# A change to a kernel

A Trainium2 kernel in raw Bass. Each change is traced through the code before it is run; then its result is given, and at the end why.

## The inputs

From the reference program:

~~~python
kernel_name = 'mk_macaron_d1_jaxref_r4_f9b17d'
~~~

The reference program's inputs, by name, type and shape:

~~~text
L0_attn_x: float32 [4, 512, 512]
L0_attn_Wq: float32 [2048, 512]
L0_attn_Wk: float32 [2048, 512]
L0_attn_Wv: float32 [2048, 512]
L0_attn_Wa: float32 [2048, 512]
L0_attn_ba: float32 [2048]
L0_attn_Wb: float32 [16, 512]
L0_attn_bb: float32 [16]
L0_attn_qconv_w: float32 [2048, 4]
L0_attn_qconv_b: float32 [2048]
L0_attn_kconv_w: float32 [2048, 4]
L0_attn_kconv_b: float32 [2048]
L0_attn_vconv_w: float32 [2048, 4]
L0_attn_vconv_b: float32 [2048]
L0_attn_Wg: float32 [2048, 512]
L0_attn_Wo: float32 [512, 2048]
L0_attn_ln_w: float32 [128]
L0_attn_ln_b: float32 [128]
L0_ffn_lut: float32 [16]
L0_ffn_gate_idx: int32 [1376, 512]
L0_ffn_up_idx: int32 [1376, 512]
L0_ffn_down_idx: int32 [512, 1376]
~~~

## The kernel

This version passes the check below. Parts that the changes do not touch are left out, as marked.

~~~python
from contextlib import ExitStack
import concourse.bass as bass
from concourse import mybir
F32 = mybir.dt.float32
BF16 = mybir.dt.bfloat16
I32 = mybir.dt.int32
ALU = mybir.AluOpType
ACT = mybir.ActivationFunctionType
AX = mybir.AxisListType
P = 128
B, T, HID = 4, 512, 512
TOK = B * T
H, D, K = 16, 128, 4
C = H * D
N = B * H
INTER, LUT = 1376, 16
KH = HID // P
OT = (INTER + P - 1) // P
OLAST = INTER - (OT - 1) * P
BLK = 512
NBLK = TOK // BLK
TT = BLK // P
EPS = 1e-5
S2 = 1.0 / D
CH = 16
SUP = 32
CPS = SUP // CH
NCH = T // CH
DH = 64
NP = N * D // DH
KW = 6 * CH
# ... lines 32 to 40 left out
class Steps:
    def __init__(self, sem, per, turn):
        self.sem, self.per, self.turn, self.n = sem, per, turn, 0
    def mark(self, ins):
        ins.then_inc(self.sem, 1)
        self.n += 1
        return self.n
    def wait(self, eng, n):
        eng.wait_ge(self.sem, self.turn * self.per + n)
    def end(self):
        assert self.n == self.per, (self.n, self.per)
class Space:
    def __init__(self, nc, ctx, tag):
        self.nc, self.ctx, self.tag = nc, ctx, tag
    def sb(self, name, shape, dt=F32):
        return self.ctx.enter_context(self.nc.sbuf_tensor(f"{self.tag}_{name}", shape, dt))
# ... lines 57 to 59 left out
    def sem(self, name):
        return self.ctx.enter_context(self.nc.semaphore(f"{self.tag}_{name}"))
    def sems(self, name, n):
        return [self.sem(f"{name}{j}") for j in range(n)]
def identity_step(pool, ident, sem):
    pool.memset(ident[:, :], 0.0).then_inc(sem, 1)
    pool.wait_ge(sem, 1)
    pool.affine_select(out=ident[:, :], in_=ident[:, :], compare_op=ALU.not_equal, fill=1.0, base=0,
                       pattern=[[-1, P]], channel_multiplier=1).then_inc(sem, 1)
def dequantise(nc, wg, wu, wd, lut, gate_idx, up_idx, down_idx, wg_d, wu_d, wd_d):
    with ExitStack() as ctx:
# ... lines 71 to 109 left out
        def _(act):
            for n, (m, src, dst) in enumerate(pieces):
# ... lines 112 to 117 left out
                act.activation(idxb[n % 2][:, 0:w], src, ACT.Copy).then_inc(cast_done, 1)
        @block.vector
        def _(dve):
            dve.wait_ge(lut_in, 16)
            for n, (m, src, dst) in enumerate(pieces):
                w = src.shape[1]
                dve.wait_ge(cast_done, n + 1)
                for k in range(LUT):
# ... lines 126 to 128 left out
                    if k == 0:
                        dve.tensor_scalar(dst, hot[0][:, 0:w], lut_sb[:, 0:1], None, ALU.mult).then_inc(acc_done, 1)
                    else:
                        dve.wait_ge(acc_done, LUT * n + k)
                        dve.scalar_tensor_tensor(dst, hot[k % 2][:, 0:w], lut_sb[:, k:k + 1], dst,
                                                 ALU.mult, ALU.add).then_inc(acc_done, 1)
def ffn(nc, tag, wg, wu, wd, src, dst, load=None):
    with ExitStack() as ctx:
        s_ = Space(nc, ctx, tag)
# ... lines 138 to 140 left out
        xnT = s_.sb("xnT", [P, KH, BLK])
        hT = s_.sb("hT", [P, OT, BLK])
        sil = [s_.sb(f"sil{j}", [P, BLK]) for j in range(2)]
        st = s_.sb("st", [P, TT, 6])
        mv = s_.sb("mv", [P, TT, 2])
        ve = s_.sb("ve", [P, TT])
        half = s_.sb("half", [P, TT])
        rstd = s_.sb("rstd", [P, TT])
        hold = s_.sb("hold", [P, 1])
        ident = s_.sb("ident", [P, P])
        tp = s_.ps("tp", 2)
        pg = s_.ps("pg", 2)
# ... lines 153 to 160 stand in the diff
        rstd_done = s_.sem("rstd_done")
        xn_done = s_.sem("xn_done")
        tp_done = s_.sem("tp_done")
        tp_free = s_.sem("tp_free")
        gate_done = s_.sem("gate_done")
# ... lines 166 to 169 left out
        y_done = s_.sem("y_done")
        xv = src.rearrange("(b t p) h -> b p t h", t=TT, p=P)
        yv = dst.rearrange("(b t p) h -> b p t h", t=TT, p=P)
# ... lines 173 to 175 left out
        def _(sp):
            if load:
                for w, d in load:
                    sp.dma_start(w[:, :, :], d).then_inc(w_in, 16)
            with sp.Fori(0, NBLK // 2) as i:
                for u in range(2):
                    sp.wait_ge(y_out[u], i * 16)
# ... lines 183 to 191 stand in the diff
                    pool.tensor_tensor(rstd[:, :], ve[:, :], half[:, :], ALU.pow).then_inc(rstd_done, 1)
                    pool.wait_ge(y_done, (i * 2 + u + 1) * TT)
                    pool.dma_start(yv[i * 2 + u], y[u][:, :, :]).then_inc(y_out[u], 16)
            for u in range(2):
                pool.wait_ge(y_out[u], 16 * NBLK // 2)
        @block.tensor
# ... lines 198 to 204 stand in the diff
                for u in range(2):
                    blk = i * 2 + u
                    pe.wait_ge(xn_done, (blk + 1) * TT)
                    for k in range(KH):
                        pe.wait_ge(tp_free, blk * KH + k + 1)
                        for t in range(TT):
                            last = pe.transpose(tp[k % 2][:, t * P:(t + 1) * P], xn[:, t, k * P:(k + 1) * P], ident[:, :])
                        last.then_inc(tp_done, 1)
                    pe.wait_ge(tp_free, blk * KH + KH + BANKS)
                    for o in range(OT):
# ... lines 215 to 217 left out
                        for k in range(KH):
                            last = pe.matmul(pg[bank][0:m, :], wg[:, k, o * P:o * P + m], xnT[:, k, :],
                                             start=(k == 0), stop=(k == KH - 1))
                        last.then_inc(gate_done, 1)
                        for k in range(KH):
                            last = pe.matmul(pu[bank][0:m, :], wu[:, k, o * P:o * P + m], xnT[:, k, :],
                                             start=(k == 0), stop=(k == KH - 1))
                        last.then_inc(up_done, 1)
                    pe.wait_ge(h_done, blk * OT + OT + BANKS)
                    for t in range(TT):
                        if t >= 2:
                            pe.wait_ge(y_done, blk * TT + t - 1)
                        else:
                            pe.wait_ge(y_done, blk * TT)
                        for o in range(OT):
                            m = P if o < OT - 1 else OLAST
                            last = pe.matmul(po[t % 2][:, :], hT[0:m, o, t * P:(t + 1) * P], wd[0:m, o, :],
                                             start=(o == 0), stop=(o == OT - 1))
                        last.then_inc(o_done, 1)
# ... lines 237 to 251 left out
        def _(dve):
            with dve.Fori(0, NBLK // 2) as i:
                for u in range(2):
# ... lines 255 to 268 left out
                    for t in range(TT):
                        dve.tensor_scalar(xn[:, t, :], x[u][:, t, :], mv[:, t, 0:1], rstd[:, t:t + 1],
                                          ALU.subtract, ALU.mult).then_inc(xn_done, 1)
                    for o in range(OT):
# ... lines 273 to 277 left out
                        dve.tensor_tensor(hT[0:m, o, :], sil[bank][0:m, :], pu[bank][0:m, :], ALU.mult).then_inc(h_done, 1)
                    for t in range(TT):
                        dve.wait_ge(o_done, blk * TT + t + 1)
                        dve.wait_ge(y_out[u], i * 16)
                        dve.scalar_tensor_tensor(y[u][:, t, :], po[t % 2][:, :], 0.5, x[u][:, t, :],
                                                 ALU.mult, ALU.add).then_inc(y_done, 1)
def decays(nc, x1, xnT_d, a_d, beta_d, Wa, ba, Wb, bb):
    with ExitStack() as ctx:
        s_ = Space(nc, ctx, "dc")
        x = [s_.sb(f"x{j}", [P, TT, HID]) for j in range(2)]
        xn = s_.sb("xn", [P, TT, HID])
        xnT = s_.sb("xnT", [P, KH, TOK])
        st = s_.sb("st", [P, TT, 6])
        mv = s_.sb("mv", [P, TT, 2])
        ve = s_.sb("ve", [P, TT])
        half = s_.sb("half", [P, TT])
        rstd = s_.sb("rstd", [P, TT])
        ident = s_.sb("ident", [P, P])
        wa = [s_.sb(f"wa{j}", [P, KH, BLK]) for j in range(2)]
        wb = s_.sb("wb", [P, KH, 2 * H])
        bab = s_.sb("bab", [P, C])
        bbc = s_.sb("bbc", [2 * H, 1])
        RA = 4
        sa = [s_.sb(f"sa{j}", [P, BLK]) for j in range(RA)]
# ... lines 302 to 309 stand in the diff
        stats = s_.sem("stats")
        rstd_done = s_.sem("rstd_done")
        xn_done = s_.sem("xn_done")
        tp_done = s_.sem("tp_done")
        tp_free = s_.sem("tp_free")
# ... lines 315 to 321 left out
        sig_done = s_.sem("sig_done")
        a_out = s_.sems("a_out", RA)
        xv = x1.rearrange("(b t p) h -> b p t h", t=TT, p=P)
        wav = Wa.rearrange("(k p) c -> p k c", p=P)
        NT = TOK // P
        CB = C // BLK
        block = ctx.enter_context(nc.Block())
        @block.sync
        def _(sp):
            sp.dma_start(x[0][:, :, :], xv[0]).then_inc(x_in[0], 16)
            sp.dma_start(x[1][:, :, :], xv[1]).then_inc(x_in[1], 16)
            sp.dma_start(wb[:, :, :], Wb.rearrange("(k p) c -> p k c", p=P)).then_inc(w_in, 16)
            sp.dma_start(bab[:, :], ba.rearrange("(o c) -> o c", o=1).broadcast_to([P, C])).then_inc(w_in, 16)
            sp.dma_start(bbc[:, :], bb.rearrange("(c o) -> c o", o=1)).then_inc(w_in, 16)
            for u in range(2):
                sp.dma_start(wa[u][:, :, :], wav[:, :, u * BLK:(u + 1) * BLK]).then_inc(wa_in[u], 16)
            for blk in range(2, NBLK):
                sp.wait_ge(xn_done, (blk - 1) * TT)
                sp.dma_start(x[blk % 2][:, :, :], xv[blk]).then_inc(x_in[blk % 2], 16)
            sp.wait_ge(tp_free, NBLK * KH + 2)
            sp.dma_start(xnT_d, xnT[:, :, :]).then_inc(xnT_out, 16)
            sp.wait_ge(nbeta_done, B)
            bv = beta_d.rearrange("(b q) c t -> q b c t", b=B)
            for b in range(B):
                sp.dma_start(bv[:, b, :, 0:T], be[:, b]).then_inc(beta_out, 16)
            for cb in range(CB):
# ... lines 348 to 351 left out
                with sp.Fori(0, NT // RA) as j:
                    for r in range(RA):
                        sp.wait_ge(sig_done, j * RA + (cb * NT + r + 1))
                        sp.dma_start(a_d[r * P:(r + 1) * P, j, cb * BLK:(cb + 1) * BLK], sa[r][:, :])\
                          .then_inc(a_out[r], 16)
            sp.wait_ge(xnT_out, 16)
            sp.wait_ge(beta_out, 16 * B)
            for r in range(RA):
# ... lines 360 to 368 stand in the diff
        @block.tensor
# ... lines 370 to 376 stand in the diff
                    pe.wait_ge(tp_free, blk * KH + k + 1)
                    for t in range(TT):
                        last = pe.transpose(tp[k % 2][:, t * P:(t + 1) * P], xn[:, t, k * P:(k + 1) * P], ident[:, :])
                    last.then_inc(tp_done, 1)
            pe.wait_ge(tp_free, NBLK * KH + 2)
            pe.wait_ge(w_in, 48)
            for b in range(B):
                if b >= 2:
                    pe.wait_ge(beta_done, b - 1)
                for k in range(KH):
                    last = pe.matmul(tp[b % 2][0:2 * H, :], wb[:, k, :], xnT[:, k, b * T:(b + 1) * T],
                                     start=(k == 0), stop=(k == KH - 1))
                last.then_inc(b_done, 1)
            with pe.Fori(0, CB // 2) as i:
                for u in range(2):
                    pe.wait_ge(wa_in[u], (i + 1) * 16)
                    for t in range(NT):
                        n = (i * 2 + u) * NT + t
                        pe.wait_ge(sum_done, n + 1)
                        for k in range(KH):
                            last = pe.matmul(pa[t % 4][:, :], xnT[:, k, t * P:(t + 1) * P], wa[u][:, k, :],
                                             start=(k == 0), stop=(k == KH - 1))
                        last.then_inc(pa_done, 1)
        @block.scalar
        def _(act):
            for blk in range(NBLK):
                for k in range(KH):
                    act.wait_ge(tp_done, blk * KH + k + 1)
                    act.activation(xnT[:, k, blk * BLK:(blk + 1) * BLK], tp[k % 2][:, :], ACT.Copy).then_inc(tp_free, 1)
            act.wait_ge(w_in, 48)
            for b in range(B):
                act.wait_ge(b_done, b + 1)
                act.activation(be[:, b, 0, :], tp[b % 2][0:2 * H, :], ACT.Sigmoid, bias=bbc[:, 0:1]).then_inc(beta_done, 1)
# ... lines 410 to 417 left out
        def _(dve):
            for blk in range(NBLK):
# ... lines 420 to 423 left out
                steps.wait(dve, n)
                for t in range(TT):
                    m = steps.mark(dve.bn_aggr(mv[:, t, :], st[:, t, :]))
                steps.wait(dve, m)
                steps.mark(dve.tensor_scalar(ve[:, :], mv[:, :, 1], EPS, None, ALU.add))
                steps.end()
                dve.wait_ge(rstd_done, blk + 1)
                if blk:
                    dve.wait_ge(tp_done, blk * KH)
                for t in range(TT):
                    dve.tensor_scalar(xn[:, t, :], x[blk % 2][:, t, :], mv[:, t, 0:1], rstd[:, t:t + 1],
                                      ALU.subtract, ALU.mult).then_inc(xn_done, 1)
            dve.wait_ge(w_in, 48)
            for cb in range(CB):
                with dve.Fori(0, NT // RA) as j:
                    for r in range(RA):
                        dve.wait_ge(pa_done, j * RA + (cb * NT + r + 1))
                        dve.wait_ge(a_out[r], (j + cb * (NT // RA)) * 16)
                        dve.tensor_tensor(sa[r][:, :], pa[r][:, :], bab[:, cb * BLK:(cb + 1) * BLK], ALU.add)\
                           .then_inc(sum_done, 1)
def heads(nc, xnT_d, kq_d, kt_d, v_d, Wqkv, conv):
    with ExitStack() as ctx:
        s_ = Space(nc, ctx, "hd")
        xnT = s_.sb("xnT", [P, KH, TOK])
# ... lines 448 to 450 left out
        ident = s_.sb("ident", [P, P])
        R = 4
        yr = [s_.sb(f"y{j}", [P, T]) for j in range(R)]
        kq = [[s_.sb(f"kq{u}{b}", [P, T, 2]) for b in range(B)] for u in range(2)]
        vr = [s_.sb(f"v{b}", [P, T]) for b in range(B)]
        tr = [s_.sb(f"t{j}", [P, TT, P]) for j in range(B)]
        kp = [s_.sb(f"kp{j}", [P, 3, TT, P], BF16) for j in range(B)]
# ... lines 458 to 464 stand in the diff
        cwh_done = s_.sem("cwh_done")
        proj_done = s_.sem("proj_done")
        conv_open = s_.sem("conv_open")
        taps = s_.sem("taps")
        conv_done = s_.sem("conv_done")
# ... lines 470 to 476 left out
        kq_out = [s_.sems(f"kq_out{u}", B) for u in range(2)]
        v_out = s_.sems("v_out", B)
        k_out = s_.sems("k_out", B)
# ... lines 480 to 497 left out
        def _(sp):
            for b in range(B):
                sp.dma_start(xnT[:, :, b * T:(b + 1) * T], xnT_d[:, :, b * T:(b + 1) * T]).then_inc(x_in, 16)
            with sp.Fori(0, H // 2) as i:
                for n in range(NU + LAG_EV):
                    if n < NU and UNITS[n][1] == 2:
                        u, m, b = UNITS[n]
                        sp.wait_ge(silu_done, i * NU + n + 1)
                        sp.dma_start(kq_d[:, b * H + i * 2 + u, 0:T, :], kq[u][b][:, :, :]).then_inc(kq_out[u][b], 16)
                    if n - LAG_K3 in nth and UNITS[n - LAG_K3][1] == 0:
                        u, m, b = UNITS[n - LAG_K3]
                        sp.wait_ge(k3_done, i * NKV + u * B + b + 1)
                        for part in range(3):
                            dst = kt_d[part, 0:T, b, :].rearrange("(t p) (i c) -> i p t c", p=P, c=2 * D)[i]
                            sp.dma_start(dst[:, :, u * D:(u + 1) * D], kp[b][:, part, :, :]).then_inc(k_out[b], 16)
            for b in range(B):
                for u in range(2):
                    sp.wait_ge(kq_out[u][b], 16 * (H // 2))
# ... lines 516 to 522 stand in the diff
                    pool.wait_ge(proj_done, i * NU)
                    pool.dma_start(w[u][:, :, :, :], Wqkv[i * 2 + u]).then_inc(w_in[u], 16)
                for u in range(2):
                    for b in range(B):
                        pool.wait_ge(v_free, i * NKV + u * B + b + 1)
                        dst = v_d[0:T, b, :].rearrange("(t p) (h c) -> h p t c", p=P, c=D)
                        pool.dma_start(dst[i * 2 + u], tr[b][:, :, :]).then_inc(v_out[b], 16)
            for b in range(B):
                pool.wait_ge(v_out[b], 16 * H)
# ... lines 532 to 538 stand in the diff
                    u, m, b = UNITS[n]
                    if m == 0 and b == 0:
                        pe.wait_ge(w_in[u], (i + 1) * 16)
                    pe.wait_ge(conv_done, i * NU + n + 1)
                    for k in range(KH):
                        last = pe.matmul(pp[n % R][:, :], w[u][:, m, k, :], xnT[:, k, b * T:(b + 1) * T],
                                         start=(k == 0), stop=(k == KH - 1))
                    last.then_inc(proj_done, 1)
                    if n - LAG_TR in nth:
# ... lines 548 to 550 left out
                        for t in range(TT):
                            last = pe.transpose(pt[j % 2][:, t * P:(t + 1) * P],
                                                result(n - LAG_TR)[:, t * P:(t + 1) * P], ident[:, :])
                        last.then_inc(tr_done, 1)
        @block.scalar
        def _(act):
# ... lines 557 to 565 left out
            with act.Fori(0, H // 2) as i:
                for n in range(NU):
                    u, m, b = UNITS[n]
                    if m == 0 and b == 0:
                        act.wait_ge(conv_done, i * NU + R)
                        act.activation(cwh[u][:, :, :], cw[:, bass.ds(i * 2 + u, 1), :, :].rearrange("p o m k -> p (o m) k"),
                                       ACT.Copy).then_inc(cwh_done, 1)
# ... lines 573 to 596 left out
        def _(dve):
            with dve.Fori(0, H // 2) as i:
                for n in range(NU):
# ... lines 600 to 602 left out
                    for j in range(1, K):
                        ins = dve.scalar_tensor_tensor(y[:, j:T], p[:, 0:T - j], cwh[u][:, m, K - 1 - j:K - j],
# ... lines 605 to 620 left out
def scan(nc, kq_d, kt_d, v_d, a_d, beta_d, g_d, z_d, w_d, o_d):
    with ExitStack() as ctx:
        s_ = Space(nc, ctx, "sc")
# ... lines 624 to 633 left out
        g2 = [s_.sb(f"g2{j}", [P, CH + 1, 2, CH]) for j in range(2)]
        z = s_.sb("z", [P, CH, 2, DH])
        zq = s_.sb("zq", [P, CH, DH])
        base = s_.sb("base", [P, CH, DH])
        pk = s_.sb("pk", [P, CH, DH])
        hist = s_.sb("hist", [P, CH * (CH + 1) // 2, DH])
# ... lines 640 to 653 left out
        kq_in = s_.sems("kq_in", 2)
        kt_in = s_.sem("kt_in")
        a_in = s_.sems("a_in", 2)
        g2_in = s_.sems("g2_in", 2)
        g_done = s_.sem("g_done")
        gs_done = s_.sem("gs_done")
        gs_out = s_.sems("gs_out", 2)
        z_done = s_.sem("z_done")
        zs_done = s_.sem("zs_done")
        z_out = s_.sems("z_out", 4)
        z_in = s_.sem("z_in")
        w_out = s_.sems("w_out", 3)
# ... lines 666 to 669 left out
        o_out = s_.sem("o_out")
        step = s_.sem("step")
        w_in = s_.sem("w_in")
# ... lines 673 to 676 left out
        S_dec = s_.sem("S_dec")
        S_done = s_.sem("S_done")
        LOOP = 8
        TURNS = NCH // LOOP
        GB = N * SUP // SBLK
# ... lines 682 to 691 stand in the diff
        ov_d = o_d.rearrange("t b (q d) -> (b q) t d", d=DH)
        block = ctx.enter_context(nc.Block())
        def load_chunk(sp, u, t0):
            sp.dma_start(av[u][:, :, :], av_d[:, bass.ds(t0, CH), :]).then_inc(a_in[u], 16)
            sp.dma_start(vv[u][:, :, :], vv_d[:, bass.ds(t0, CH), :]).then_inc(a_in[u], 16)
            sp.dma_start(bt[u][:, :, :], beta_d[:, :, bass.ds(t0, CH)]).then_inc(a_in[u], 16)
        def load_kt(sp, t0):
            for r, parts in STACK:
                for part in range(parts):
                    lo = r + part * CH
                    sp.dma_start(kt[lo:lo + CH, :, :].rearrange("s n d -> s (n d)"),
                                 kt_d[part, bass.ds(t0, CH)].rearrange("t b c -> t (b c)")).then_inc(kt_in, 16)
        def load_g(sp, u, par, j):
            for half in range(2):
                for q in range(2):
                    src = gdv[par, j * CH:(j + 1) * CH, q, :, j * CH:(j + 1) * CH].rearrange("t n s -> n t s")
                    dst = g2[u][half:P:2, q:q + CH, 1 - q, :]
                    sp.dma_start(dst, src).then_inc(g2_in[u], 16)
        @block.sync
        def _(sp):
            sp.dma_start(kq[0][:, :, :, :], kq_d[:, :, 0:SUP, :]).then_inc(kq_in[0], 16)
            load_chunk(sp, 0, 0)
            sp.dma_start(kq_d[:, :, T:T + SUP, :], kq_d[:, :, 0:SUP, :]).then_inc(pad_done, 16)
            for d in (a_d, v_d):
                sp.dma_start(d[T:T + CH], d[0:CH]).then_inc(pad_done, 16)
            sp.dma_start(beta_d[:, :, T:T + CH], beta_d[:, :, 0:CH]).then_inc(pad_done, 16)
# ... lines 718 to 725 left out
            with sp.Fori(0, TURNS) as i:
                for cc in range(LOOP):
# ... lines 728 to 745 left out
                    if j == CPS - 1:
# ... lines 747 to 752 left out
                        for m in range(2):
                            sp.wait_ge(gs_out[m], (i * SPT + cc // CPS + 2) * (16 * GB // 2))
                        load_g(sp, nu, (cc // CPS + 1) % 2, 0)
                    for part in range(3):
                        if part < 2:
                            sp.wait_ge(wp_done, c * 2 + (part + 1))
                        else:
                            sp.wait_ge(step, c * STEP + (W_END + 2))
                        sp.dma_start(w_d[part * CH:(part + 1) * CH, :].rearrange("s (p d) -> p s d", d=DH),
                                     wp[:, part, :, :]).then_inc(w_out[part], 16)
                    for part, (r, copies) in enumerate(STACK):
                        sp.wait_ge(w_out[part], c * 16 + 16)
                        for lo in range(r, r + copies * CH, CH):
                            sp.dma_start(wt[lo:lo + CH, :, :].rearrange("s n d -> s (n d)"),
                                         w_d[part * CH:(part + 1) * CH, :]).then_inc(w_in, 16)
# ... lines 768 to 773 left out
        def _(act):
            def g_banks(sup):
                for m in range(GB):
                    act.wait_ge(g_done, sup * GB + m + 1)
                    act.wait_ge(gs_out[m % 2], sup * (16 * GB // 2) + 16 * (m // 2))
                    act.activation(gs[m % 2][:, :], pG[m % 2][0:2 * SUP, :], ACT.Copy).then_inc(gs_done, 1)
            g_banks(0)
            with act.Fori(0, TURNS) as i:
                for cc in range(LOOP):
                    c = i * LOOP + cc
                    if cc % CPS == CPS - 1:
# ... lines 785 to 795 stand in the diff
                    act.wait_ge(step, c * STEP + W_END)
                    act.wait_ge(w_out[0], c * 16)
                    act.activation(wp[:, 0, :, :], w_at(CH - 1), ACT.Copy).then_inc(wp_done, 1)
                    act.wait_ge(step, c * STEP + (W_END + 1))
                    act.wait_ge(w_out[1], c * 16)
                    act.activation(wp[:, 1, :, :], pk[:, :, :], ACT.Copy).then_inc(wp_done, 1)
                    q_terms(CH - 2)
                    q_terms(CH - 1)
                    for m in range(NSB):
# ... lines 805 to 808 left out
                        act.activation(za[32 * q:32 * q + 32, mm * NPB:(mm + 1) * NPB, :].rearrange("p n d -> p (n d)"),
                                       pz[m % 2][0:32, :], ACT.Copy).then_inc(zs_done, 1)
# ... lines 811 to 815 left out
        def _(pe):
            def g_banks(sup, par):
                for m in range(GB):
# ... lines 819 to 822 left out
                    for n in range(GN):
                        x = kq[par][:, m * GN + n, :, :]
                        last = pe.matmul(pG[m % 2][0:2 * SUP, n * SUP:(n + 1) * SUP], x.rearrange("p t a -> p (t a)"), x[:, :, 0],
                                         start=True, stop=True)
                    last.then_inc(g_done, 1)
# ... lines 828 to 831 left out
            with pe.Fori(0, TURNS) as i:
                for cc in range(LOOP):
# ... lines 834 to 849 left out
                    def update(m):
                        if m >= 2:
                            pe.wait_ge(S_done, c * NSB + m - 1)
                        for n in range(NPB):
                            nn = m * NPB + n
                            last = pe.matmul(pU[m % 2][:, n * D:(n + 1) * D], kt[0:KW, nn, :], wt[0:KW, nn, :],
                                             start=True, stop=True)
                        last.then_inc(U_done, 1)
                    def project(m):
                        pe.wait_ge(S_done, c * NSB + m + 1)
                        if m >= 2:
                            pe.wait_ge(zs_done, (c + 1) * NSB + m - 1)
                        else:
                            pe.wait_ge(zs_done, (c + 1) * NSB)
                        for n in range(NPB):
                            nn = m * NPB + n
                            last = pe.matmul(pz[m % 2][0:32, n * D:(n + 1) * D],
                                             kq[par1][:, nn, j1 * CH:(j1 + 1) * CH, :].rearrange("p t a -> p (t a)"), S[:, nn, :],
                                             start=True, stop=True)
                        last.then_inc(z_done, 1)
# ... lines 870 to 929 left out
        def _(dve):
            dve.wait_ge(start, 5)
            with dve.Fori(0, TURNS) as i:
                for cc in range(LOOP):
# ... lines 934 to 938 left out
                    n = st.mark(dve.tensor_tensor(pk[:, :, :], z[:, :, 0, :], nbA[:, :, :], ALU.mult))
                    st.wait(dve, n)
                    n = st.mark(dve.tensor_tensor(base[:, :, :], pk[:, :, :], vv[u][:, :, :], ALU.add))
                    dve.wait_ge(g2_in[u], (i * 4 + cc // 2 + 1) * 64)
                    for t in range(CH):
                        w = w_at(t)
                        if t:
                            st.wait(dve, n)
                            st.mark(dve.tensor_tensor(w[:, 0:t, :], w_at(t - 1), mid(av[u][:, t, :], 1, t), ALU.mult))
                            st.wait(dve, red)
                            n = st.mark(dve.scalar_tensor_tensor(w[:, t, :], rk[:, :], bt[u][:, 1, t:t + 1], base[:, t, :],
                                                                 ALU.mult, ALU.add))
                        st.wait(dve, n)
                        if t < CH - 1:
                            dst = pk[:, 0:t + 1, :] if t else rk[:, :].unsqueeze(1)
                            red = st.mark(dve.tensor_tensor(dst, w, mid(g2[u][:, t + 1, 1, 0:t + 1], 2, DH), ALU.mult))
                            if t:
                                st.wait(dve, red)
                                red = st.mark(dve.tensor_reduce(rk[:, :], pk[:, 0:t + 1, :].rearrange("p s d -> p d s"),
                                                                AX.X, ALU.add))
                    assert st.n == W_END
                    def bank(m):
                        return S[:, m * NPB:(m + 1) * NPB, :].rearrange("p n d -> p (n d)")
                    def decay(banks):
                        for m in banks:
                            dve.wait_ge(A_done, c * NSB + m + 1)
                            dve.tensor_tensor(bank(m), bank(m), pA[m % 2][:, :], ALU.mult).then_inc(S_dec, 1)
                    decay(range(0, 2))
                    dve.wait_ge(wp_done, c * 2 + 1)
                    st.mark(dve.tensor_tensor(pk[:, :, :], w_at(CH - 1), wp[:, 0, :, :], ALU.subtract))
                    decay(range(2, 4))
                    dve.wait_ge(wp_done, c * 2 + 2)
                    dve.wait_ge(w_out[2], c * 16)
                    st.mark(dve.tensor_tensor(wp[:, 2, :, :], pk[:, :, :], wp[:, 1, :, :], ALU.subtract))
# ... lines 973 to 987 stand in the diff
    with ExitStack() as ctx:
        s_ = Space(nc, ctx, "ao")
        wg = s_.sb("wg", [P, KH, C])
# ... lines 991 to 997 stand in the diff
        st = s_.sb("st", [P, H, 6])
        mv = s_.sb("mv", [P, H, 2])
        ve = s_.sb("ve", [P, H])
        half = s_.sb("half", [P, H])
# ... lines 1002 to 1015 stand in the diff
        rstd_done = s_.sem("rstd_done")
        on_done = s_.sem("on_done")
        g_done = s_.sem("g_done")
        t_done = s_.sem("t_done")
        sig_done = s_.sem("sig_done")
        aff_done = s_.sem("aff_done")
        gated = s_.sem("gated")
        p_done = s_.sem("p_done")
        y_done = s_.sem("y_done")
        y_out = s_.sem("y_out")
        ov = o_d.rearrange("(t p) b c -> b p t c", p=P)
        xv = x1.rearrange("(b t p) h -> b p t h", t=TT, p=P)
        yv = x2.rearrange("(b t p) h -> b p t h", t=TT, p=P)
        STATS = 2 * H + 1
# ... lines 1030 to 1131 stand in the diff
        return nc.dram_tensor(name, tuple(shape), dt, kind="Internal").ap()
    ffn_d = [scratch(n + "_d", s) for n, s in ffn_w]
    x1, x2 = scratch("x1_d", [TOK, HID]), scratch("x2_d", [TOK, HID])
    xnT_d = scratch("xnT_d", [P, KH, TOK])
    a_d, v_d = (scratch(n, [T + CH, B, C]) for n in ("a_d", "v_d"))
    kt_d = scratch("kt_d", [3, T, B, C], BF16)
    o_d = scratch("o_d", [T, B, C])
    beta_d = scratch("beta_d", [NP, 2, T + CH])
    kq_d = scratch("kq_d", [P, N, T + SUP, 2])
    z_d = scratch("z_d", [4, 2 * CH, N * D // 4])
    w_d = scratch("w_d", [3 * CH, N * D], BF16)
# ... lines 1143 to 1146 left out
    def first(wg, wu, wd):
        dequantise(nc, wg, wu, wd, t["lut"], t["gate_idx"], t["up_idx"], t["down_idx"], *ffn_d)
        ffn(nc, "f1", wg, wu, wd, t["x"], x1)
    def second(wg, wu, wd):
        ffn(nc, "f2", wg, wu, wd, x2, t["out"], load=list(zip((wg, wu, wd), ffn_d)))
    with_weights("m1", first)
    decays(nc, x1, xnT_d, a_d, beta_d, t["Wa"], t["ba"], t["Wb"], t["bb"])
    heads(nc, xnT_d, kq_d, kt_d, v_d, t["Wqkv"], t["conv"])
    scan(nc, kq_d, kt_d, v_d, a_d, beta_d, g_d, z_d, w_d, o_d)
    attn_out(nc, x1, xnT_d, o_d, x2, t["Wg"], t["Wo"], t["ln_w"], t["ln_b"])
    with_weights("m2", second)
def kernel(**inputs):
# ... lines 1159 to 1162 left out
    per_head = lambda W: W.reshape(H, D, KH, P).transpose(0, 3, 2, 1)
# ... lines 1164 to 1181 left out
~~~

## The check

Each version is built for the chip and then run in the instruction-level simulator with its race detector on. The run must end, and the outputs must be finite and agree with the reference within bounds. A version can fail by a data race, a semaphore race, a deadlock, NaN or inf, wrong values, a read of memory that it has not written, or a refusal by the build. The simulator fills memory that was never written with NaN and refuses most reads of bytes that still belong to an earlier tile.

## Change 1, to the kernel above

~~~diff
--- before.py
+++ after.py
@@ -153,8 +153,7 @@
         pu = s_.ps("pu", 2)
         po = s_.ps("po", 2)
         w_in = s_.sem("w_in")
-        ident_done = s_.sem("ident_done")
-        half_done = s_.sem("half_done")
+        consts_done = s_.sem("consts_done")
         x_in = s_.sems("x_in", 2)
         y_out = s_.sems("y_out", 2)
         stats = s_.sem("stats")
@@ -183,9 +182,9 @@
                     sp.dma_start(x[u][:, :, :], xv[i * 2 + u]).then_inc(x_in[u], 16)
         @block.gpsimd
         def _(pool):
-            identity_step(pool, ident, ident_done)
-            pool.memset(half[:, :], -0.5).then_inc(half_done, 1)
-            pool.wait_ge(half_done, 1)
+            identity_step(pool, ident, consts_done)
+            pool.memset(half[:, :], -0.5).then_inc(consts_done, 1)
+            pool.wait_ge(consts_done, 3)
             with pool.Fori(0, NBLK // 2) as i:
                 for u in range(2):
                     pool.wait_ge(stats, (i * 2 + u + 1) * (2 * TT + 1))
@@ -198,7 +197,7 @@
         def _(pe):
             pe.sem_inc(tp_free, BANKS)
             pe.sem_inc(h_done, BANKS)
-            pe.wait_ge(ident_done, 2)
+            pe.wait_ge(consts_done, 2)
             if load:
                 pe.wait_ge(w_in, 16 * len(load))
             with pe.Fori(0, NBLK // 2) as i:
@@ -302,8 +301,7 @@
         be = s_.sb("be", [2 * H, B, 2, T])
         tp = s_.ps("tp", 2)
         pa = s_.ps("pa", 4)
-        ident_done = s_.sem("ident_done")
-        half_done = s_.sem("half_done")
+        consts_done = s_.sem("consts_done")
         x_in = s_.sems("x_in", 2)
         w_in = s_.sem("w_in")
         wa_in = s_.sems("wa_in", 2)
@@ -360,9 +358,9 @@
                 sp.wait_ge(a_out[r], 16 * CB * NT // RA)
         @block.gpsimd
         def _(pool):
-            identity_step(pool, ident, ident_done)
-            pool.memset(half[:, :], -0.5).then_inc(half_done, 1)
-            pool.wait_ge(half_done, 1)
+            identity_step(pool, ident, consts_done)
+            pool.memset(half[:, :], -0.5).then_inc(consts_done, 1)
+            pool.wait_ge(consts_done, 3)
             for blk in range(NBLK):
                 pool.wait_ge(stats, (blk + 1) * (2 * TT + 1))
                 pool.tensor_tensor(rstd[:, :], ve[:, :], half[:, :], ALU.pow).then_inc(rstd_done, 1)
@@ -370,7 +368,7 @@
         def _(pe):
             pe.sem_inc(tp_free, 2)
             pe.sem_inc(sum_done, 4)
-            pe.wait_ge(ident_done, 2)
+            pe.wait_ge(consts_done, 2)
             for blk in range(NBLK):
                 pe.wait_ge(xn_done, (blk + 1) * TT)
                 for k in range(KH):
@@ -458,7 +456,7 @@
         kr = [s_.sb(f"kr{j}", [P, TT, P]) for j in range(2)]
         pp = s_.ps("pp", R)
         pt = s_.ps("pt", 2)
-        ident_done = s_.sem("ident_done")
+        consts_done = s_.sem("consts_done")
         x_in = s_.sem("x_in")
         w_in = s_.sems("w_in", 2)
         cw_in = s_.sem("cw_in")
@@ -516,7 +514,7 @@
                 sp.wait_ge(k_out[b], 48 * H)
         @block.gpsimd
         def _(pool):
-            identity_step(pool, ident, ident_done)
+            identity_step(pool, ident, consts_done)
             pool.dma_start(cw[:, :, :, :], conv.rearrange("h p m k -> p h m k")).then_inc(cw_in, 16)
             with pool.Fori(0, H // 2) as i:
                 for u in range(2):
@@ -532,7 +530,7 @@
         @block.tensor
         def _(pe):
             pe.sem_inc(conv_done, R)
-            pe.wait_ge(ident_done, 2)
+            pe.wait_ge(consts_done, 2)
             pe.wait_ge(x_in, 16 * B)
             with pe.Fori(0, H // 2) as i:
                 for n in range(NU):
@@ -682,10 +680,12 @@
         GN = SBLK // SUP
         PREP = CH + 7
         W_END = 3 + 4 * (CH - 2) + 2
-        STEP = W_END + 2 + CH - 1
+        STEP = W_END + 2 + CH
         SPT = LOOP // CPS
+        def terms(t):
+            return hist[:, t * (t + 1) // 2:(t + 1) * (t + 2) // 2, :]
         def w_at(t):
-            return hist[:, t * (t + 1) // 2:(t + 1) * (t + 2) // 2, :] if t else base[:, 0:1, :]
+            return terms(t) if t else base[:, 0:1, :]
         gdv = g_d
         av_d = a_d.rearrange("t b (q d) -> (b q) t d", d=DH)
         vv_d = v_d.rearrange("t b (q d) -> (b q) t d", d=DH)
@@ -785,11 +785,9 @@
                         g_banks(i * SPT + cc // CPS + 1)
                     def q_terms(t):
                         for x in range(t + 1):
-                            dst = w_at(t)[:, x, :] if t else o[:, 0, :]
-                            ins = act.activation(dst, w_at(t)[:, x, :], ACT.Copy, scale=g2[cc % 2][:, t + 1, 0, x:x + 1])
+                            ins = act.activation(terms(t)[:, x, :], w_at(t)[:, x, :], ACT.Copy, scale=g2[cc % 2][:, t + 1, 0, x:x + 1])
                         ins.then_inc(pq_done, 1)
                     act.wait_ge(g2_in[cc % 2], (i * 4 + cc // 2 + 1) * 64)
-                    act.wait_ge(o_out, c * 16)
                     for t in range(CH - 2):
                         act.wait_ge(step, c * STEP + 4 * t + 4)
                         q_terms(t)
@@ -973,15 +971,16 @@
                     decay(range(4, NSB))
                     def q_sum(t):
                         dve.wait_ge(pq_done, c * CH + t + 1)
-                        st.mark(dve.tensor_reduce(o[:, t, :], w_at(t).rearrange("p s d -> p d s"), AX.X, ALU.add))
-                    BETWEEN = 12
+                        st.mark(dve.tensor_reduce(o[:, t, :], terms(t).rearrange("p s d -> p d s"), AX.X, ALU.add))
+                    BETWEEN = 13
+                    dve.wait_ge(o_out, c * 16)
                     for m in range(NSB):
                         dve.wait_ge(U_done, c * NSB + m + 1)
                         dve.wait_ge(S_dec, c * NSB + m + 1)
                         dve.tensor_tensor(bank(m), bank(m), pU[m % 2][:, :], ALU.add).then_inc(S_done, 1)
                         if m < BETWEEN:
-                            q_sum(m + 1)
-                    for t in range(BETWEEN + 1, CH):
+                            q_sum(m)
+                    for t in range(BETWEEN, CH):
                         q_sum(t)
                     st.end()
 def attn_out(nc, x1, xnT_d, o_d, x2, Wg, Wo, ln_w, ln_b):
@@ -991,7 +990,7 @@
         wo = s_.sb("wo", [P, H, HID])
         lnw = s_.sb("lnw", [P, 1])
         lnb = s_.sb("lnb", [P, 1])
-        o = [s_.sb(f"o{j}", [P, TT, C]) for j in range(2)]
+        o = s_.sb("o", [P, TT, C])
         oT = s_.sb("oT", [P, H, T])
         xnT = s_.sb("xnT", [P, KH, T])
         x = s_.sb("x", [P, TT, HID])
@@ -1002,14 +1001,16 @@
         rstd = s_.sb("rstd", [P, H])
         hold = s_.sb("hold", [P, 1])
         ident = s_.sb("ident", [P, P])
-        gg = [s_.sb(f"g{j}", [P, T]) for j in range(2)]
+        gg = s_.sb("g", [P, H, T])
         pg = s_.ps("pg", 2)
         pt = s_.ps("pt", 2)
         po = s_.ps("po", 2)
-        ident_done = s_.sem("ident_done")
-        half_done = s_.sem("half_done")
-        w_in = s_.sem("w_in")
-        o_in = s_.sems("o_in", 2)
+        consts_done = s_.sem("consts_done")
+        ln_in = s_.sem("ln_in")
+        wg_in = s_.sems("wg_in", 2)
+        wo_in = s_.sem("wo_in")
+        o_in = s_.sem("o_in")
+        o0_in = s_.sems("o0_in", 2)
         xT_in = s_.sem("xT_in")
         x_in = s_.sem("x_in")
         stats = s_.sem("stats")
@@ -1030,102 +1031,132 @@
         block = ctx.enter_context(nc.Block())
         @block.sync
         def _(sp):
-            sp.dma_start(lnw[:, :], ln_w.rearrange("(c o) -> c o", o=1)).then_inc(w_in, 16)
-            sp.dma_start(lnb[:, :], ln_b.rearrange("(c o) -> c o", o=1)).then_inc(w_in, 16)
-            sp.dma_start(wg[:, :, :], Wg.rearrange("(k p) c -> p k c", p=P)).then_inc(w_in, 16)
-            sp.dma_start(wo[:, :, :], Wo.rearrange("(k p) c -> p k c", p=P)).then_inc(w_in, 16)
-            with sp.Fori(0, B // 2) as i:
-                for u in range(2):
-                    b = i * 2 + u
-                    sp.wait_ge(t_done, i * (2 * H))
-                    sp.dma_start(o[u][:, :, :], ov[b]).then_inc(o_in[u], 16)
-                    sp.wait_ge(g_done, b * H)
-                    sp.dma_start(xnT[:, :, :], xnT_d[:, :, bass.ds(b * T, T)]).then_inc(xT_in, 16)
-                    sp.wait_ge(y_out, b * 16)
-                    sp.dma_start(x[:, :, :], xv[b]).then_inc(x_in, 16)
+            sp.dma_start(o[:, 0, :], o_d[0:P, 0, :]).then_inc(o0_in[0], 16)
+            sp.dma_start(xnT[:, :, :], xnT_d[:, :, 0:T]).then_inc(xT_in, 16)
+            wgv = Wg.rearrange("(k p) c -> p k c", p=P)
+            sp.dma_start(wg[:, :, 0:C // 2], wgv[:, :, 0:C // 2]).then_inc(wg_in[0], 16)
+            sp.dma_start(o[:, 1:TT, :], ov[0][:, 1:TT, :]).then_inc(o0_in[1], 16)
+            sp.dma_start(wg[:, :, C // 2:C], wgv[:, :, C // 2:C]).then_inc(wg_in[1], 16)
+            sp.dma_start(lnw[:, :], ln_w.rearrange("(c o) -> c o", o=1)).then_inc(ln_in, 16)
+            sp.dma_start(lnb[:, :], ln_b.rearrange("(c o) -> c o", o=1)).then_inc(ln_in, 16)
+            sp.dma_start(x[:, :, :], xv[0]).then_inc(x_in, 16)
+            sp.dma_start(wo[:, :, :], Wo.rearrange("(k p) c -> p k c", p=P)).then_inc(wo_in, 16)
+            with sp.Fori(1, B) as b:
+                sp.wait_ge(g_done, b * H)
+                sp.dma_start(xnT[:, :, :], xnT_d[:, :, bass.ds(b * T, T)]).then_inc(xT_in, 16)
+                sp.wait_ge(t_done, b * H)
+                sp.dma_start(o[:, :, :], ov[b]).then_inc(o_in, 16)
+                sp.wait_ge(y_out, b * 16)
+                sp.dma_start(x[:, :, :], xv[b]).then_inc(x_in, 16)
         @block.gpsimd
         def _(pool):
-            identity_step(pool, ident, ident_done)
-            pool.memset(half[:, :], -0.5).then_inc(half_done, 1)
-            pool.wait_ge(half_done, 1)
-            with pool.Fori(0, B) as b:
+            identity_step(pool, ident, consts_done)
+            pool.memset(half[:, :], -0.5).then_inc(consts_done, 1)
+            pool.wait_ge(consts_done, 3)
+            def rstds(b):
                 for t in range(TT):
-                    pool.wait_ge(stats, (b * TT + t + 1) * STATS)
+                    pool.wait_ge(stats, b * (TT * STATS) + (t + 1) * STATS)
                     pool.tensor_tensor(rstd[:, :], ve[:, :], half[:, :], ALU.pow).then_inc(rstd_done, 1)
+            def store(b):
                 pool.wait_ge(y_done, b * TT + TT)
                 pool.dma_start(yv[b], x[:, :, :]).then_inc(y_out, 16)
+            rstds(0)
+            with pool.Fori(0, B - 1) as b:
+                rstds(b + 1)
+                store(b)
+            store(B - 1)
             pool.wait_ge(y_out, 16 * B)
         @block.tensor
         def _(pe):
-            pe.sem_inc(gated, 2)
-            pe.wait_ge(ident_done, 2)
-            pe.wait_ge(w_in, 64)
-            with pe.Fori(0, B // 2) as i:
-                for u in range(2):
-                    b = i * 2 + u
-                    pe.wait_ge(xT_in, b * 16 + 16)
-                    pe.wait_ge(on_done, (b * TT + TT) * H)
+            def gates(b, waits):
+                for h in range(H):
+                    if waits and h % (H // 2) == 0:
+                        pe.wait_ge(wg_in[h // (H // 2)], 16)
+                    pe.wait_ge(sig_done, b * H + h + 1)
+                    for k in range(KH):
+                        last = pe.matmul(pg[h % 2][:, :], wg[:, k, h * D:(h + 1) * D], xnT[:, k, :],
+                                         start=(k == 0), stop=(k == KH - 1))
+                    last.then_inc(g_done, 1)
+            def project(b):
+                pe.wait_ge(on_done, (b * TT + TT) * H)
+                for h in range(H):
+                    pe.wait_ge(aff_done, b * H + h + 1)
+                    for t in range(TT):
+                        last = pe.transpose(pt[h % 2][:, t * P:(t + 1) * P], o[:, t, h * D:(h + 1) * D], ident[:, :])
+                    last.then_inc(t_done, 1)
+                pe.wait_ge(gated, b * H + H)
+                for t in range(TT):
+                    if t >= 2:
+                        pe.wait_ge(y_done, b * TT + t - 1)
+                    else:
+                        pe.wait_ge(y_done, b * TT)
                     for h in range(H):
-                        pe.wait_ge(gated, b * H + h + 1)
-                        for k in range(KH):
-                            last = pe.matmul(pg[h % 2][:, :], wg[:, k, h * D:(h + 1) * D], xnT[:, k, :],
-                                             start=(k == 0), stop=(k == KH - 1))
-                        last.then_inc(g_done, 1)
-                        for t in range(TT):
-                            last = pe.transpose(pt[h % 2][:, t * P:(t + 1) * P], o[u][:, t, h * D:(h + 1) * D], ident[:, :])
-                        last.then_inc(t_done, 1)
-                    pe.wait_ge(gated, b * H + H + 2)
-                    for t in range(TT):
-                        if t >= 2:
-                            pe.wait_ge(y_done, b * TT + t - 1)
-                        else:
-                            pe.wait_ge(y_done, b * TT)
-                        for h in range(H):
-                            last = pe.matmul(po[t % 2][:, :], oT[:, h, t * P:(t + 1) * P], wo[:, h, :],
-                                             start=(h == 0), stop=(h == H - 1))
-                        last.then_inc(p_done, 1)
+                        last = pe.matmul(po[t % 2][:, :], oT[:, h, t * P:(t + 1) * P], wo[:, h, :],
+                                         start=(h == 0), stop=(h == H - 1))
+                    last.then_inc(p_done, 1)
+            pe.sem_inc(sig_done, 2)
+            pe.sem_inc(aff_done, 2)
+            pe.wait_ge(consts_done, 2)
+            pe.wait_ge(xT_in, 16)
+            gates(0, True)
+            pe.wait_ge(wo_in, 16)
+            with pe.Fori(0, B - 1) as b:
+                project(b)
+                pe.wait_ge(xT_in, b * 16 + 32)
+                gates(b + 1, False)
+            project(B - 1)
         @block.scalar
         def _(act):
-            act.wait_ge(w_in, 64)
+            act.wait_ge(ln_in, 32)
             with act.Fori(0, B) as b:
                 for h in range(H):
                     act.wait_ge(g_done, b * H + h + 1)
-                    act.wait_ge(gated, b * H + h + 1)
-                    act.activation(gg[h % 2][:, :], pg[h % 2][:, :], ACT.Sigmoid).then_inc(sig_done, 1)
+                    act.wait_ge(gated, b * H)
+                    act.activation(gg[:, h, :], pg[h % 2][:, :], ACT.Sigmoid).then_inc(sig_done, 1)
+                for h in range(H):
                     act.wait_ge(t_done, b * H + h + 1)
                     act.wait_ge(p_done, b * TT)
                     act.activation(oT[:, h, :], pt[h % 2][:, :], ACT.Identity, bias=lnb[:, 0:1], scale=lnw[:, 0:1])\
                        .then_inc(aff_done, 1)
         @block.vector
         def _(dve):
-            with dve.Fori(0, B // 2) as i:
-                for u in range(2):
-                    b = i * 2 + u
-                    dve.wait_ge(o_in[u], i * 16 + 16)
-                    for t in range(TT):
-                        s = Steps(stats, STATS, b * TT + t)
-                        for h in range(H):
-                            n = s.mark(dve.bn_stats(st[:, h, :], o[u][:, t, h * D:(h + 1) * D]))
-                        s.wait(dve, n)
-                        dve.memset(hold[:, :], 0.0)
-                        for h in range(H):
-                            n = s.mark(dve.bn_aggr(mv[:, h, :], st[:, h, :]))
-                        s.wait(dve, n)
-                        s.mark(dve.tensor_scalar(ve[:, :], mv[:, :, 1], EPS / S2, None, ALU.add))
-                        s.end()
-                        dve.wait_ge(rstd_done, b * TT + t + 1)
-                        for h in range(H):
-                            blk = o[u][:, t, h * D:(h + 1) * D]
-                            dve.tensor_scalar(blk, blk, mv[:, h, 0:1], rstd[:, h:h + 1], ALU.subtract, ALU.mult)\
-                               .then_inc(on_done, 1)
-                    for h in range(H):
-                        dve.wait_ge(sig_done, b * H + h + 1)
-                        dve.wait_ge(aff_done, b * H + h + 1)
-                        dve.tensor_tensor(oT[:, h, :], oT[:, h, :], gg[h % 2][:, :], ALU.mult).then_inc(gated, 1)
-                    dve.wait_ge(x_in, b * 16 + 16)
-                    for t in range(TT):
-                        dve.wait_ge(p_done, b * TT + t + 1)
-                        dve.tensor_tensor(x[:, t, :], x[:, t, :], po[t % 2][:, :], ALU.add).then_inc(y_done, 1)
+            def normalise(b, t):
+                s = Steps(stats, STATS, b * TT + t)
+                for h in range(H):
+                    n = s.mark(dve.bn_stats(st[:, h, :], o[:, t, h * D:(h + 1) * D]))
+                s.wait(dve, n)
+                dve.memset(hold[:, :], 0.0)
+                for h in range(H):
+                    n = s.mark(dve.bn_aggr(mv[:, h, :], st[:, h, :]))
+                s.wait(dve, n)
+                s.mark(dve.tensor_scalar(ve[:, :], mv[:, :, 1], EPS / S2, None, ALU.add))
+                s.end()
+                dve.wait_ge(rstd_done, b * TT + t + 1)
+                for h in range(H):
+                    blk = o[:, t, h * D:(h + 1) * D]
+                    dve.tensor_scalar(blk, blk, mv[:, h, 0:1], rstd[:, h:h + 1], ALU.subtract, ALU.mult)\
+                       .then_inc(on_done, 1)
+            def gate(b):
+                for h in range(H):
+                    dve.wait_ge(aff_done, b * H + h + 3)
+                    dve.tensor_tensor(oT[:, h, :], oT[:, h, :], gg[:, h, :], ALU.mult).then_inc(gated, 1)
+                dve.wait_ge(x_in, b * 16 + 16)
+            def residual(b, t):
+                dve.wait_ge(p_done, b * TT + t + 1)
+                dve.tensor_tensor(x[:, t, :], x[:, t, :], po[t % 2][:, :], ALU.add).then_inc(y_done, 1)
+            for t in range(TT):
+                if t < 2:
+                    dve.wait_ge(o0_in[t], 16)
+                normalise(0, t)
+            with dve.Fori(0, B - 1) as b:
+                gate(b)
+                dve.wait_ge(o_in, b * 16 + 16)
+                for t in range(TT):
+                    normalise(b + 1, t)
+                    residual(b, t)
+            gate(B - 1)
+            for t in range(TT):
+                residual(B - 1, t)
 def program(nc, t):
     ffn_w = [("wg", [P, KH, INTER]), ("wu", [P, KH, INTER]), ("wd", [P, OT, HID])]
     def scratch(name, shape, dt=F32):
~~~

### Trace

1. The diff, hunk by hunk.
 - `ffn`, `decays`: `ident_done` and `half_done` become `consts_done`; pool waits 3, PE waits 2.
 - `heads`: `ident_done` is renamed.
 - `scan`: `STEP` grows by one; `terms(t)` is added, with `terms(0)` in `hist` slot 0; `q_terms(0)` writes there and not to `o`; the `o_out` wait moves from ACT to DVE; `q_sum(0)` is added; `BETWEEN` is 13.
 - `attn_out` buffers: one `o`, `gg` `[P, H, T]`; semaphores `ln_in`, `wg_in`, `wo_in`, `o_in`, `o0_in`.
 - `attn_out` bodies: SP peels batch 0; pool, PE, ACT and DVE are reordered so that batch b+1's normalise interleaves with batch b's residual.

2. `consts_done`. Pool: memset ident (+1), wait 1, affine_select (+1), memset half (+1), wait 3. Can PE's wait for 2 be met by the two memsets while the affine_select is unfinished? The half memset is issued with no wait behind the affine_select. The Trainium skill's GPSIMD page states that a core starts instruction N+1 only after its share of N, and that an instruction completes when all eight cores are done. The half memset therefore cannot complete before the affine_select has. All three increments come from one engine in that order, so value 2 means the identity is built. The half memset touches other bytes than `ident`, so the missing wait between these neighbours leaves no stale read. The pool's `pow` reads `half` after 3.

3. `heads` has only the two identity increments, and PE waits 2. Closed.

4. `scan` step count. `W_END` = 3 + 56 + 2 = 61. Marks: pk, base (2), t=0 one (3), t=1..14 four each (59), t=15 two (61). Then two marks for the splits and the `q_sum`s. With `BETWEEN` 13, the in-loop calls give t=0..12 provided NSB is at least 13; the rest give 13..15. `pU[m % 2][:, n*D:(n+1)*D]` in one 512-column bank allows NPB at most 4, so NSB is at least 64/4 = 16. That makes 16 sums: 61+2+16 = 79 = `STEP`, and `st.end()` holds.

5. `terms(0)` is `hist[:, 0:1, :]`; `terms(1)` begins at slot 1, so slot 0 overlaps no other triangle. ACT's t=0 wait is step c*79+4, the mark of the t=1 multiply, which reads `base[:, 0]`. `base[:, 0]` is written by mark 2, so ACT reads finished data. Could ACT overwrite slot 0 in chunk c+1 while DVE's `q_sum(0)` of chunk c still reads it? Step (c+1)*79+4 needs all 79 marks of chunk c, that reduce included. Could DVE overwrite `base` while ACT reads it? DVE waits `pq_done` c*16+1 and above in chunk c before the next chunk. Both directions close.

6. The removed ACT `o_out` wait. ACT no longer writes `o`. DVE is the only writer shown, and `dve.wait_ge(o_out, c * 16)` stands before the first `q_sum`. Does it add a cycle? Previously DVE waited for `wp_done`, issued by ACT behind its own `o_out` wait, at an earlier point of the chunk. The dependency already existed. The store of `o` stands in lines not printed; the visible waits are scaled by `STEP`.
 The operand of `q_sum(0)` is [P, DH, 1] reduced to [P, DH], a legal reduce over one element.

7. `attn_out` space. `o` loses 4*2048*4 = 32 KiB; `gg` goes from 4 to 32 KiB. Net 4 KiB less.

8. First data. `o_d[0:P, 0, :]` equals `ov[0][:, 0, :]`. DVE waits `o0_in[0]` for t=0 and `o0_in[1]` for t=1; t=2 and 3 lie in the same second DMA. PE waits `xT_in` 16, `wg_in[0]` at h=0 (columns 0..1023, h 0..7) and `wg_in[1]` at h=8. ACT waits `ln_in` 32 for both vectors, `wo_in` precedes `project(0)`, and `x_in` 16 precedes the residual. Every semaphore has its full count awaited.

9. PSUM `pg`. PE seeds `sig_done` with 2; head h waits b*16+h+1, so h=2 in b=0 needs 3, one sigmoid done, the one on bank 0. At b=1, h=0 the value 17 means 15 sigmoids, the last being index 14 on bank 0; h=1 needs all 16. `pt` with `aff_done` counts likewise. For `po`, t=2 waits `y_done` b*4+1, the residual of t=0. The banks are protected.

10. `gg` without a `sig_done` wait on DVE. `gate` waits `aff_done` b*16+h+3, that is 2 + (h+1) affines. PE's waits show only sigmoids 0..13 done; are 14 and 15 finished? ACT issues all sixteen sigmoids before any affine, and the PSUM page states that ScalarE's queue is strict FIFO; the affine's completion follows theirs. The unchanged `q_terms` also signals only its last activation for several writes. The seed is ordered: affines start after `t_done`, issued by PE behind its `sem_inc`. The reverse hazard, sigmoids of b+1 over `gg`, closes with `act.wait_ge(gated, b * H)`: the seed of `gated` is gone, and b*16 is exactly all earlier gates.

11. `oT`. ACT's affine for b waits `p_done` b*4, all earlier projections. DVE multiplies in place after it; PE waits `gated` b*16+16. Ordered.

12. Single `o`. SP reloads at `t_done` b*16, after all transposes of b-1; those waited `on_done` b*64 in total, so DVE's in-place writes are also behind. DVE reads batch b+1 after `o_in` b*16+16: b=0 needs 16, the first DMA on that semaphore; b=2 needs 48, the third. `xnT` reload waits `g_done` b*16; PE waits b*16+32 for `gates(b + 1)`. `x` reload waits `y_out` b*16.

13. Is there a cycle? In DVE's trip b: `gate(b)` needs affines, which need PE's transposes of b and all sigmoids of b, both after finished `gates(b)`. Then `normalise(b + 1, 0)` needs the `o` load, which SP issues at `t_done` (b+1)*16, before its own wait on `y_out`. Rstd comes from the pool's `rstds(b + 1)`, placed before `store(b)`. `residual(b, 0)` needs `p_done`, whose PE matmul waits only `gated` and old `y_done`. PE's t=2 waits residual 0, already reached. `store(b)` then releases SP's `x` load for b+1, awaited at the end of `gate(b + 1)`. The last trip, b=2, normalises 3; `gate(3)` and four residuals follow, and `store(3)` ends the pool. No cycle.

14. Counts: the pool's wait (b+1)*132 + (t+1)*33 matches `Steps` turn ((b+1)*4+t)*33 plus 33. `rstd` is rewritten only after DVE's next `ve` mark, behind its readers in the FIFO.

15. Weighing. No step leaves a fault. The riskiest new access is `gate`'s read of `gg` with no direct sigmoid wait, closed by `dve.wait_ge(aff_done, b * H + h + 3)` with ACT's FIFO; second is PE's wait for 2 on the shared `consts_done`, closed by pool order. The unseen store of `o` remains. The forecast is a pass.

Verdict before the run: it passes the check (chance of passing: 84 in 100).

### Result

The version passed the check.

## Why change 1 passed

A near version failed with a semaphore race:

~~~text
SemaphoreRace: DVE (I-14576) waits for semaphore $225 ao_o_in >= 16, which can be met by SP (I-13781) (incremented it to 16) and also by SP (I-13789) (incremented it to 64): on hardware the wait may pass after either.
~~~

From that version to this one (the hunks that bear on the fault; 10 others are left out):

~~~diff
--- before.py
+++ after.py
@@ -1008,10 +1006,10 @@
         pt = s_.ps("pt", 2)
         po = s_.ps("po", 2)
-        ident_done = s_.sem("ident_done")
-        half_done = s_.sem("half_done")
+        consts_done = s_.sem("consts_done")
         ln_in = s_.sem("ln_in")
-        wg_in = s_.sem("wg_in")
+        wg_in = s_.sems("wg_in", 2)
         wo_in = s_.sem("wo_in")
         o_in = s_.sem("o_in")
+        o0_in = s_.sems("o0_in", 2)
         xT_in = s_.sem("xT_in")
         x_in = s_.sem("x_in")
@@ -1034,12 +1032,10 @@
         @block.sync
         def _(sp):
-            sp.dma_start(o[:, 0, :], o_d[0:P, 0, :]).then_inc(o_in, 16)
+            sp.dma_start(o[:, 0, :], o_d[0:P, 0, :]).then_inc(o0_in[0], 16)
             sp.dma_start(xnT[:, :, :], xnT_d[:, :, 0:T]).then_inc(xT_in, 16)
             wgv = Wg.rearrange("(k p) c -> p k c", p=P)
-            for q in range(TT):
-                sp.dma_start(wg[:, :, q * C // TT:(q + 1) * C // TT], wgv[:, :, q * C // TT:(q + 1) * C // TT])\
-                  .then_inc(wg_in, 16)
-                if q:
-                    sp.dma_start(o[:, q, :], o_d[q * P:(q + 1) * P, 0, :]).then_inc(o_in, 16)
+            sp.dma_start(wg[:, :, 0:C // 2], wgv[:, :, 0:C // 2]).then_inc(wg_in[0], 16)
+            sp.dma_start(o[:, 1:TT, :], ov[0][:, 1:TT, :]).then_inc(o0_in[1], 16)
+            sp.dma_start(wg[:, :, C // 2:C], wgv[:, :, C // 2:C]).then_inc(wg_in[1], 16)
             sp.dma_start(lnw[:, :], ln_w.rearrange("(c o) -> c o", o=1)).then_inc(ln_in, 16)
             sp.dma_start(lnb[:, :], ln_b.rearrange("(c o) -> c o", o=1)).then_inc(ln_in, 16)
@@ -1050,18 +1046,24 @@
                 sp.dma_start(xnT[:, :, :], xnT_d[:, :, bass.ds(b * T, T)]).then_inc(xT_in, 16)
                 sp.wait_ge(t_done, b * H)
-                sp.dma_start(o[:, :, :], ov[b]).then_inc(o_in, 16 * TT)
+                sp.dma_start(o[:, :, :], ov[b]).then_inc(o_in, 16)
                 sp.wait_ge(y_out, b * 16)
                 sp.dma_start(x[:, :, :], xv[b]).then_inc(x_in, 16)
         @block.gpsimd
         def _(pool):
-            identity_step(pool, ident, ident_done)
-            pool.memset(half[:, :], -0.5).then_inc(half_done, 1)
-            pool.wait_ge(half_done, 1)
-            with pool.Fori(0, B) as b:
+            identity_step(pool, ident, consts_done)
+            pool.memset(half[:, :], -0.5).then_inc(consts_done, 1)
+            pool.wait_ge(consts_done, 3)
+            def rstds(b):
                 for t in range(TT):
-                    pool.wait_ge(stats, (b * TT + t + 1) * STATS)
+                    pool.wait_ge(stats, b * (TT * STATS) + (t + 1) * STATS)
                     pool.tensor_tensor(rstd[:, :], ve[:, :], half[:, :], ALU.pow).then_inc(rstd_done, 1)
+            def store(b):
                 pool.wait_ge(y_done, b * TT + TT)
                 pool.dma_start(yv[b], x[:, :, :]).then_inc(y_out, 16)
+            rstds(0)
+            with pool.Fori(0, B - 1) as b:
+                rstds(b + 1)
+                store(b)
+            store(B - 1)
             pool.wait_ge(y_out, 16 * B)
         @block.tensor
@@ -1069,6 +1071,6 @@
             def gates(b, waits):
                 for h in range(H):
-                    if waits and h % TT == 0:
-                        pe.wait_ge(wg_in, 16 * (h // TT + 1))
+                    if waits and h % (H // 2) == 0:
+                        pe.wait_ge(wg_in[h // (H // 2)], 16)
                     pe.wait_ge(sig_done, b * H + h + 1)
                     for k in range(KH):
@@ -1144,9 +1146,10 @@
                 dve.tensor_tensor(x[:, t, :], x[:, t, :], po[t % 2][:, :], ALU.add).then_inc(y_done, 1)
             for t in range(TT):
-                dve.wait_ge(o_in, 16 * (t + 1))
+                if t < 2:
+                    dve.wait_ge(o0_in[t], 16)
                 normalise(0, t)
             with dve.Fori(0, B - 1) as b:
                 gate(b)
-                dve.wait_ge(o_in, b * (16 * TT) + 2 * 16 * TT)
+                dve.wait_ge(o_in, b * 16 + 16)
                 for t in range(TT):
                     normalise(b + 1, t)
~~~

The easiest place to break was the first batch's loads in `attn_out`, now split so that normalising can start early. SP issues them back to back, with no wait between.

The near version put four loads of `o` on `o_in`, and DVE waited `16 * (t + 1)`. Its message says that the wait for 16 can be met by the DMA that brings the count to 16 and by the one that brings it to 64. The Trainium skill's DMA page gives the rule: a DMA's 16 comes as partial increments from engines that finish independently, so a later DMA in flight can fill an earlier threshold; its remedy is one semaphore per in-flight slot.

This version has `o0_in[0]` and `o0_in[1]`, one DMA each, awaited with `dve.wait_ge(o0_in[t], 16)`. `wg_in` is split likewise. `o_in` serves later batches only, and `sp.wait_ge(t_done, b * H)` lets out one load at a time. `ln_in` carries two DMAs, but its one wait is the total, 32.

A second risk is the pool order. With the near version's loop, store(b) would wait for residuals that DVE issues after a normalise needing the next `rstd`: likely a deadlock. `rstds(b + 1)` before `store(b)` closes it.

The trace in hindsight. One word of step 10 is wrong: it calls `q_terms` unchanged, while the diff changes its destination to `terms(t)`; its single signal after the last activation is unchanged. Steps 8 and 12 decided it: one DMA on each `o0_in` and `wg_in`, the total awaited on `ln_in`, and one `o_in` load at a time (16, then 32, then 48). Step 8 gave the counts without asking whether a partial total could pass, the near version's fault. Step 13 closed the pool order, and step 10 the read of `gg`, through ACT's FIFO and the `aff_done` wait.

Step 4 inferred at least 16 banks because the definition of `NSB` is left out, and step 6 left the store of `o` open for the same reason. The pass settles both for this check, along with the shared `consts_done` count of step 2; it settles nothing about the chip.

To carry over. When one load is split into several DMAs issued without waits between them, check for each threshold awaited that every increment of its semaphore that it does not count is ordered after the wait or after the increments that it counts.
